# Tail of the attention phase and opening of the second MoE: PV output in two banks, router tail and first chunks re-timed

A Trainium2 kernel in raw Bass, reviewed for correctness before it was run.

## The reference

~~~python
import numpy as np
import jax
import jax.numpy as jnp
def _softmax(x, axis=-1):
    return jax.nn.softmax(x, axis=axis)
def _gelu(x):
    return jax.nn.gelu(x, approximate=True)
def _silu(x):
    return jax.nn.silu(x)
def _sigmoid(x):
    return jax.nn.sigmoid(x)
def _layernorm(x, axis=-1, eps=1e-05):
    m = jnp.mean(x, axis=axis, keepdims=True)
    v = jnp.var(x, axis=axis, keepdims=True)
    return (x - m) / jnp.sqrt(v + eps)
def _scatter_add(tgt, idx, src, axis=0):
    return tgt.at[idx].add(src)
def _segment_sum(src, seg, n):
    return jax.ops.segment_sum(src, seg, n)
kernel_name = 'mk_macaron_d1_jaxref_r8_f9e9f6'
def setup_inputs(seed: int=0):
    np.random.seed(seed)
    _w = jnp.asarray
    def _L0_attn_setup():
        import jax, jax.numpy as jnp
        import numpy as np
        B, S, E = (4, 256, 128)
        HIDDEN = 128
        HEADS = 16
        key = jax.random.key(seed)
        k0, k1, k2, k3, k4 = jax.random.split(key, 5)
        inputs = jax.random.normal(k0, (B, S, E), dtype=jnp.float32)
        W_qkv = jax.random.normal(k1, (E, 3 * HIDDEN), dtype=jnp.float32) * 0.02
        b_qkv = jnp.zeros((3 * HIDDEN,), dtype=jnp.float32)
        W_out = jax.random.normal(k2, (HIDDEN, HIDDEN), dtype=jnp.float32) * 0.02
        b_out = jnp.zeros((HIDDEN,), dtype=jnp.float32)
        return {'inputs': inputs, 'W_qkv': W_qkv, 'b_qkv': b_qkv, 'W_out': W_out, 'b_out': b_out}
    _L0_attn_in = _L0_attn_setup()
    def _L0_ffn_setup():
        import jax, jax.numpy as jnp
        import numpy as np
        HIDDEN = 128
        MOE_FF = 64
        SHARED_FF = 352
        NUM_EXPERTS = 16
        TOP_K = 2
        NORM_TOPK = True
        key = jax.random.key(seed)
        ks = jax.random.split(key, 8)
        s = 0.02
        return {'layer_input': jax.random.normal(ks[0], (1, 256, HIDDEN), dtype=jnp.float32), 'gate_w': jax.random.normal(ks[1], (NUM_EXPERTS, HIDDEN), dtype=jnp.float32) * s, 'w_gate_up': jax.random.normal(ks[2], (NUM_EXPERTS, HIDDEN, 2 * MOE_FF), dtype=jnp.float32) * s, 'w_down': jax.random.normal(ks[3], (NUM_EXPERTS, MOE_FF, HIDDEN), dtype=jnp.float32) * s, 'shared_w_gate': jax.random.normal(ks[4], (SHARED_FF, HIDDEN), dtype=jnp.float32) * s, 'shared_w_up': jax.random.normal(ks[5], (SHARED_FF, HIDDEN), dtype=jnp.float32) * s, 'shared_w_down': jax.random.normal(ks[6], (HIDDEN, SHARED_FF), dtype=jnp.float32) * s, 'shared_gate_w': jax.random.normal(ks[7], (1, HIDDEN), dtype=jnp.float32) * s}
    _L0_ffn_in = _L0_ffn_setup()
    _d = {'L0_attn_inputs': _L0_attn_in['inputs'], 'L0_attn_W_qkv': _L0_attn_in['W_qkv'], 'L0_attn_b_qkv': _L0_attn_in['b_qkv'], 'L0_attn_W_out': _L0_attn_in['W_out'], 'L0_attn_b_out': _L0_attn_in['b_out'], 'L0_ffn_gate_w': _L0_ffn_in['gate_w'], 'L0_ffn_w_gate_up': _L0_ffn_in['w_gate_up'], 'L0_ffn_w_down': _L0_ffn_in['w_down'], 'L0_ffn_shared_w_gate': _L0_ffn_in['shared_w_gate'], 'L0_ffn_shared_w_up': _L0_ffn_in['shared_w_up'], 'L0_ffn_shared_w_down': _L0_ffn_in['shared_w_down'], 'L0_ffn_shared_gate_w': _L0_ffn_in['shared_gate_w']}
    _x0 = _d['L0_attn_inputs']
    _d['L0_attn_inputs'] = jax.random.normal(jax.random.fold_in(jax.random.key(seed), 1), (16, 256, 128), dtype=_x0.dtype)
    del _x0
    return _d
def reference(L0_attn_inputs, L0_attn_W_qkv, L0_attn_b_qkv, L0_attn_W_out, L0_attn_b_out, L0_ffn_gate_w, L0_ffn_w_gate_up, L0_ffn_w_down, L0_ffn_shared_w_gate, L0_ffn_shared_w_up, L0_ffn_shared_w_down, L0_ffn_shared_gate_w):
    def _L0_attn_ref(inputs, W_qkv, b_qkv, W_out, b_out):
        import jax, jax.numpy as jnp
        import numpy as np
        B, S, E = (4, 256, 128)
        HIDDEN = 128
        HEADS = 16
        Bv, Sv, Ev = inputs.shape
        x = inputs @ W_qkv + b_qkv
        x = x.reshape(Bv, HEADS, Sv, -1)
        q, k, v = jnp.split(x, 3, axis=-1)
        scale = (2 * HIDDEN) ** (-0.5)
        qk = jnp.einsum('bhse,bhte->bhst', q, k) * scale
        mask = jnp.triu(jnp.full((Sv, Sv), -jnp.inf, dtype=qk.dtype), k=1)
        attn = jax.nn.softmax(qk + mask, axis=-1)
        sa = jnp.einsum('bhst,bhte->bhse', attn, v).reshape(Bv, Sv, -1)
        return sa @ W_out + b_out
    def _L0_ffn_ref(layer_input, gate_w, w_gate_up, w_down, shared_w_gate, shared_w_up, shared_w_down, shared_gate_w):
        import jax, jax.numpy as jnp
        import numpy as np
        HIDDEN = 128
        MOE_FF = 64
        SHARED_FF = 352
        NUM_EXPERTS = 16
        TOP_K = 2
        NORM_TOPK = True
        B, S, D = layer_input.shape
        x = layer_input.reshape(-1, D)
        N = x.shape[0]
        shared = jax.nn.silu(x @ shared_w_gate.T) * (x @ shared_w_up.T) @ shared_w_down.T
        shared = shared * jax.nn.sigmoid(x @ shared_gate_w.T)
        logits = x @ gate_w.T
        probs = jax.nn.softmax(logits.astype(jnp.float32), axis=-1)
        rw, sel = jax.lax.top_k(probs, TOP_K)
        if NORM_TOPK:
            rw = rw / rw.sum(axis=-1, keepdims=True)
        rw = rw.astype(x.dtype)
        combine = jnp.zeros((N, NUM_EXPERTS), x.dtype).at[jnp.arange(N)[:, None], sel].set(rw)
        gu = jnp.einsum('nd,edf->nef', x, w_gate_up)
        g, h = jnp.split(gu, 2, axis=-1)
        h = jax.nn.silu(g) * h
        expert_out = jnp.einsum('nef,efd,ne->nd', h, w_down, combine)
        out = expert_out + shared
        return out.reshape(B, S, D)
    x = L0_attn_inputs
    x = x + 0.5 * _L0_ffn_ref(_layernorm(x, axis=-1), L0_ffn_gate_w, L0_ffn_w_gate_up, L0_ffn_w_down, L0_ffn_shared_w_gate, L0_ffn_shared_w_up, L0_ffn_shared_w_down, L0_ffn_shared_gate_w)
    x = x + _L0_attn_ref(_layernorm(x, axis=-1), L0_attn_W_qkv, L0_attn_b_qkv, L0_attn_W_out, L0_attn_b_out)
    x = x + 0.5 * _L0_ffn_ref(_layernorm(x, axis=-1), L0_ffn_gate_w, L0_ffn_w_gate_up, L0_ffn_w_down, L0_ffn_shared_w_gate, L0_ffn_shared_w_up, L0_ffn_shared_w_down, L0_ffn_shared_gate_w)
    return x
_drawn_inputs = setup_inputs
def setup_inputs(seed=0):
    import zlib
    import numpy as np
    out = dict(_drawn_inputs(seed))
    spreads = {'L0_attn_b_qkv': (0.0, 0.8), 'L0_attn_b_out': (0.0, 0.1)}
    factors = {'L0_attn_W_qkv': 7.103,
     'L0_attn_W_out': 6.207,
     'L0_ffn_gate_w': 8.0,
     'L0_ffn_w_gate_up': 8.0,
     'L0_ffn_w_down': 8.0,
     'L0_ffn_shared_w_gate': 8.0,
     'L0_ffn_shared_w_up': 8.0,
     'L0_ffn_shared_w_down': 8.0,
     'L0_ffn_shared_gate_w': 8.0}
    for name, (base, spread) in spreads.items():
        noise = np.random.default_rng([zlib.crc32(name.encode()), seed]).standard_normal(out[name].shape)
        drawn = base * np.exp(spread * noise) if base else spread * noise
        out[name] = jnp.asarray(drawn.astype(out[name].dtype))
    for name, factor in factors.items():
        out[name] = (out[name] * factor).astype(out[name].dtype)
    return out
~~~

## The kernel before

This version passed the check below.

Parts that the change does not touch are left out, as marked.

~~~python
from contextlib import ExitStack
import concourse.bass as bass
from concourse import mybir
F32 = mybir.dt.float32
F32R = mybir.dt.float32r
U32 = mybir.dt.uint32
BF16 = mybir.dt.bfloat16
ALU = mybir.AluOpType
ACT = mybir.ActivationFunctionType
AX = mybir.AxisListType
P = 128
BATCH, SEQ, D = 16, 256, 128
TOK = BATCH * SEQ
NT = TOK // P
BT = 4
BLK = BT * P
NBLK = TOK // BLK
EXPERTS, FF, SHARED = 16, 64, 352
NPAIR = EXPERTS * FF // P
NSH = -(-SHARED // P)
NC = NPAIR + NSH
NR = 18
GATE = EXPERTS
EPS = 1e-5
SCALE = (2 * D) ** -0.5
NEG = -(2.0 ** 127)
BIG = 3.0e38
NJ, DH = 16, 8
HT = 16
KD, KM = 3 * DH, 3 * DH + 2
RG = 32
VC = DH + 1
CW = 3 * P
OR = 0
OC = NR
OG, OU, OD = 0, P, 2 * P
OQ = OC + NC * CW
OK, OV, OO = OQ + P, OQ + 2 * P, OQ + 3 * P
WC = OO + P
PIECES = ((0, OC), (OC, OC + CW), (OC + CW, OC + 3 * CW), (OC + 3 * CW, OC + 7 * CW), (OC + 7 * CW, OC + 9 * CW), (OC + 9 * CW, OQ),
          (OQ, WC))
C_PIECES = ((0, 2), (2, 4), (4, 6), (6, NPAIR))
C_PIECES_0 = ((1, 2), (2, 4), (4, 6), (6, NPAIR))
PH = NBLK * NC
LAG = 4
NE, NHELD = NC, 6
OPEN = 23
NA, NH, NSG = 4, 4, 3
NX = 3
HS = 128
LB = 15
LP = LB + 5
NRING = 12
NPR = 4
SP0 = 3 * P
OUT_T = (61, 62, 65, 69)
NOUT = 4
STAGE_T = (10, 13, 14, 15, 16, 17, 21, 22)
ST_T = ((62, 65, 68, 70), (118, 121, 124, 125))
AG_T, XN_T = (76, HS), (84, 135)
XT_T, XB_T = (92, 100, 108, 116), 138
LG_T, IX_T, OH_T, TH_T, WG_T, CT_T = (129, 141), (130, 142), (131, 143), (132, 145), (133, 146), 134
RS_U = (32, 56)
def layer(nc, x_in, w_in, bq_in, bk_in, bv_in, bout_in, ident_in, mask_in, iota_in, out):
    with ExitStack() as ctx:
        def sb(name, shape, dt=F32):
            return ctx.enter_context(nc.sbuf_tensor(name, shape, dt))
        def sem(name):
            return ctx.enter_context(nc.semaphore(name))
        def dram(name, shape):
            return nc.dram_tensor(name, shape, F32, kind="Internal").ap()
        ps = ctx.enter_context(nc.psum_tensor("ps", [P, 8 * BLK], F32))
        def bank(i):
            return ps[:, i * BLK:(i + 1) * BLK]
        G, H, Y, T, R, X = (0, 1), (2, 3), bank(4), bank(5), bank(6), bank(7)
        O = X
        S = bank(3)
# ... lines 78 to 90 left out
        C = cq[:, :].rearrange("p (s c n) -> p s c n", s=2, c=9)
        stage = (cq[:, 0:2 * 2048].rearrange("p (q j t) -> p q j t", q=2, j=NJ),
                 cq[:, 10 * BLK:10 * BLK + 2 * 2048].rearrange("p (q j t) -> p q j t", q=2, j=NJ))
        with ExitStack() as early:
            raw = early.enter_context(nc.sbuf_tensor("raw", [P, WC], F32))
        qo, ko = sb("qo", [P, NRING, SEQ], F32R), sb("ko", [P, NRING, SEQ], F32R)
        with ExitStack() as early:
            act = early.enter_context(nc.sbuf_tensor("act", [P, NA, BLK], F32))
            ah = early.enter_context(nc.sbuf_tensor("ah", [P, NH, BLK], F32R))
            al = early.enter_context(nc.sbuf_tensor("al", [P, NH, BLK], F32R))
        prob = sb("prob", [P, NPR, 12, P])
        with ExitStack() as early:
            held = early.enter_context(nc.sbuf_tensor("held", [P, NHELD, BLK], F32))
        with ExitStack() as early:
            xh2, xl2, qh, ql, kh, kl = [early.enter_context(nc.sbuf_tensor(k, [P, BLK], F32R)) for k in (
                "xh2", "xl2", "qh", "ql", "kh", "kl")]
            vt = early.enter_context(nc.sbuf_tensor("vt", [P, 8, 64], F32))
        ot0, sat, rs_b = sb("ot0", [P, NJ, P]), sb("sat", [P, BLK]), sb("rs_b", [P, BLK])
        after = sb("after", [P, BLK])
        with ExitStack() as early:
            sg = early.enter_context(nc.sbuf_tensor("sg", [P, NSG, BLK], F32))
            y_sb = early.enter_context(nc.sbuf_tensor("y_sb", [P, BLK], F32))
# ... lines 113 to 225 left out
        def pe_xt(e, r, o=X):
# ... lines 227 to 235 left out
            if r == NBLK + 2:
                e.wait_ge(on, 32)
            for t in range(BT):
                ins = e.transpose(o[:, t * P:(t + 1) * P], xn[:, t, :], ident[:, :])
            ins.then_inc(xt, 1)
        def act_xh(e, r):
            e.wait_ge(xt, r + 1)
            if r >= NX:
                e.wait_ge(h_up, NC * (r - NX + 1))
                e.wait_ge(lgp, r - NX + 1)
            e.activation(xh[:, r % NX, :], X, ACT.Copy).then_inc(xhd, 1)
# ... lines 247 to 252 left out
        def logits_tile(e, o, r, t):
            cut = slice(t * P, (t + 1) * P)
            e.matmul(o, xh[:, r % NX, cut], wr[:, :], start=True, stop=False, skip_group_check=True)
            return e.matmul(o[:, 0:NR], xl[:, r % NX, cut], wr[:, 0:NR], start=False, stop=True, skip_group_check=True)
        def pe_logits(e, r, o=R):
            e.wait_ge(xld, r + 1)
            if r == 0:
                e.wait_ge(w_lo[0], 1)
            if r:
                e.wait_ge(cbd, r)
            if 4 <= r < NBLK:
                e.wait_ge(kld, r - 3)
            for t in range(BT):
                ins = logits_tile(e, o[:, t * 2 * NR:(t + 1) * 2 * NR], r, t)
            ins.then_inc(lgp, 1)
        lg = lgs[:, :].rearrange("p (t n) -> p t n", n=NR)
        def parts(r):
            s = scr if NBLK <= r < NBLK + 2 else R[:, 2 * P:2 * P + 196]
            one1, one2, com1 = [s[:, i * 64:(i + 1) * 64].rearrange("p (t n) -> p t n", n=EXPERTS) for i in range(3)]
            return one1, one2, com1, s[:, 192:196].rearrange("p (t n) -> p t n", n=1)
        def dve_logits(e, r, o=R):
            e.wait_ge(lgp, r + 1)
            e.tensor_reduce(lgs[:, :].rearrange("p (t n) -> p t n", n=NR), o[:, 0:BT * 2 * NR].rearrange("p (t k n) -> p t n k", t=BT, k=2),
                            AX.X, ALU.add).then_inc(lgd, 1)
        def dve_top_tile(e, r, t):
            if t == 0:
                e.wait_ge(lgd, r + 1)
                if r:
                    e.wait_ge(thd, r)
                e.tensor_copy(gap[:, :, 1:2], lg[:, :, GATE:GATE + 1])
            ins = e.max(top[:, t, :], lg[:, t, 0:EXPERTS])
            if t == BT - 1:
                ins.then_inc(tp, 1)
# ... lines 286 to 298 left out
        def dve_index(e, r):
            for t in range(BT):
                dve_index_tile(e, r, t)
        def act_tanh(e, r):
            e.wait_ge(gapd, r + 1)
            if r:
# ... lines 305 to 320 left out
        def dve_onehot(e, r):
            for k in range(2):
                dve_onehot_of(e, r, k)
        def weighted(e, r):
            one1, one2, com1, _ = parts(r)
            e.wait_ge(ohd, r + 1)
            e.wait_ge(tanh, r + 1)
            e.tensor_tensor(com1, one1, wgt[:, :, 0:1].to_broadcast([P, BT, EXPERTS]), ALU.mult)
            e.tensor_tensor(com2[:, :, :], one2, wgt[:, :, 1:2].to_broadcast([P, BT, EXPERTS]), ALU.mult).then_inc(cmd, 1)
        def combined(e, r):
            _, _, com1, _ = parts(r)
            e.wait_ge(cmd, r + 1)
# ... lines 333 to 368 left out
        def sp_c_read(e, r):
# ... lines 370 to 373 left out
            elif r == NBLK + 1:
                e.wait_ge(qcp, 32)
                e.wait_ge(kcp, 32)
            elif r >= 2:
                e.wait_ge(scaled, NC * (r - 1))
            s = r % 2
            for i, (lo_c, hi_c) in enumerate(C_PIECES):
# ... lines 381 to 386 left out
        def three(e, o, w0, a_hi, a_lo, first, last):
            e.matmul(o, wh[:, w0:w0 + P], a_hi, start=first, stop=False)
            e.matmul(o, wl[:, w0:w0 + P], a_hi, start=False, stop=False)
            return e.matmul(o, wh[:, w0:w0 + P], a_lo, start=False, stop=last)
        def pe_gate(e, n):
            b, c = n // NC, n % NC
            w0 = OC + c * CW
            if c == 0:
                e.wait_ge(xld, b + 1)
            if b == 0:
                i, parts_done = (1, 1) if c == 0 else (2, 1) if c < 3 else (3, c - 2) if c < 7 else (4, c - 6) if c < 9 else (5, c - 8)
                e.wait_ge(w_lo[i], parts_done)
            if n == PH:
                e.wait_ge(fd, HS)
            if n % PH >= 2:
                e.wait_ge(silu, n - 1)
            three(e, bank(G[n % 2]), w0 + OG, xh[:, b % NX, :], xl[:, b % NX, :], True, True).then_inc(g_up, 1)
        def pe_hidden(e, n):
            b, c = n // NC, n % NC
            w0 = OC + c * CW
            if n == PH:
                e.wait_ge(mld, 16)
            if n == PH + 1:
                e.wait_ge(lgd, NBLK + 2)
            if 2 <= n < NE + 2:
                e.wait_ge(prod, n - 1)
            elif n % PH >= 2:
                e.wait_ge(scaled, n - 1)
            three(e, bank(H[n % 2]), w0 + OU, xh[:, b % NX, :], xl[:, b % NX, :], True, True).then_inc(h_up, 1)
        def pe_up(e, n):
            pe_gate(e, n)
            pe_hidden(e, n)
        def pe_down(e, n):
            b, c = n // NC, n % NC
            e.wait_ge(lo, n + 1)
            if c == 0:
                if b:
                    e.wait_ge(yc, b)
                if b == NBLK:
                    e.wait_ge(ex, 4 * 64)
            three(e, Y, OC + c * CW + OD, ah[:, n % NH, :], al[:, n % NH, :], c == 0, c == NC - 1).then_inc(down, 1)
        def act_silu(e, n):
            e.wait_ge(g_up, n + 1)
            if n >= NSG:
                e.wait_ge(prod, n - NSG + 1)
            if n == PH:
                e.wait_ge(s_wr[0], 64 * 4)
            e.activation(sg[:, n % NSG, :], bank(G[n % 2]), ACT.Silu).then_inc(silu, 1)
        def act_hi(e, n):
            e.wait_ge(scaled, n + 1)
# ... lines 437 to 439 left out
        def dve_prod(e, n):
# ... lines 441 to 444 left out
            h = bank(H[n % 2])
            e.tensor_tensor(held[:, n % NHELD, :] if n < NE else h, sg[:, n % NSG, :], h, ALU.mult).then_inc(prod, 1)
        def dve_scale(e, n):
            b, c = n // NC, n % NC
# ... lines 449 to 451 left out
            for i, (lo_c, _) in enumerate(C_PIECES_0 if b == 0 else C_PIECES):
                if c == lo_c:
                    e.wait_ge(c_rd[b % 2][i], (48 if i == 3 else 32) * (b // 2 + 1))
            if n == PH:
                e.wait_ge(pv, 64)
# ... lines 457 to 466 left out
        def act_y(e, b):
            e.wait_ge(down, NC * (b + 1))
            if b:
                e.wait_ge(yt, b)
            e.activation(y_sb[:, :], Y, ACT.Copy).then_inc(yc, 1)
        def pe_y(e, b):
            e.wait_ge(yc, b + 1)
            e.wait_ge(cTd, min(b + 3, NBLK) if b < NBLK else min(b + 3, 2 * NBLK))
            if b >= NBLK:
                e.wait_ge(xq, min(b - NBLK + 2, NBLK - NOUT))
# ... lines 477 to 584 left out
        def act_ones(e):
            e.wait_ge(scaled, PH)
            e.activation(stage[1][:, 1, :, :], plus[:, 0:1].unsqueeze(2).to_broadcast([P, NJ, P]), ACT.Identity, bias=plus[:, 0:1]).then_inc(onz, 1)
        def pool_bias(e, b):
            e.wait_ge(xnd2, b + 1)
# ... lines 590 to 678 left out
        def dve_ml(e, q, o):
            e.wait_ge(mhd, q + 1)
            e.tensor_tensor(ml[:, q % 2, :], o[0:32, :], mh[:, q % 2, :].bitcast(F32), ALU.subtract).then_inc(mld, 1)
        def send_max(e, q, l):
            e.wait_ge((mhd, mld)[l], q + 1)
            u, src = (4 * q) % NRING, (mh, ml)[l]
            e.dma_start(qo[KD + l::RG, u:u + 4, :].bitcast(F32), src[:, q % 2, :].bitcast(F32)).then_inc(mr[q % 2], 16)
        def pe_weight_mask(e, b):
            k = 2 * b
# ... lines 688 to 690 left out
        def pe_weights(e, b):
# ... lines 692 to 696 left out
            for i in range(2):
                k, r = 2 * b + i, slice(RG * (g0 + i), RG * (g0 + i) + KM)
                if k >= 3 and g0 + i:
                    e.wait_ge(ex, k - 2)
                o = bank(4 + k % 3)[:, 0:3 * P].rearrange("p (c n) -> p c n", c=3)[:, 0:3:2, :]
                e.matmul(o, ko[r, s, 0:P], qo[r, s, :], start=(g0 + i > 0), stop=True,
                         skip_group_check=True, tile_position=(RG * (g0 + i), 0))
            for i in range(2):
                k, r = 2 * b + i, slice(RG * (g0 + i), RG * (g0 + i) + KM)
                e.matmul(bank(4 + k % 3)[:, P:2 * P], ko[r, s, P:2 * P], qo[r, s, P:2 * P], start=(g0 + i > 0), stop=True,
                         skip_group_check=True, tile_position=(RG * (g0 + i), 0)).then_inc(sc, 1)
        def weights_of(v, g):
            return prob[:, v % NPR, 9:12, :] if g == 0 else prob[:, v % NPR, g - 1:g + 6:3, :]
        def act_exp(e, k):
            v, g = k // 4, k % 4
            e.wait_ge(sc, k + 1)
            if g == 0 and v >= NPR:
                e.wait_ge(pv, v - NPR + 1)
            if k == 0:
                e.wait_ge(down, PH)
                e.wait_ge(lo, PH)
            e.activation(weights_of(v, g), bank(4 + k % 3)[:, 0:3 * P].rearrange("p (c n) -> p c n", c=3), ACT.Exp).then_inc(ex, 1)
        def pool_causal(e, v):
            e.wait_ge(ex, 4 * v + 4)
            w = prob[:, v % NPR, 0:6, :].rearrange("p k (j t) -> p k j t", t=8)
            e.affine_select(out=w, in_=w, compare_op=ALU.is_ge, fill=0.0, base=0,
                            pattern=[[0, 6], [1, NJ], [HT, 8]], channel_multiplier=-1).then_inc(cz, 1)
        def pe_pv(e, v):
            b, u = v // 8, v % 8
            e.wait_ge(cz, v + 1)
            if u == 0:
                e.wait_ge(l_v[b % 3], 16 * (b // 3 + 1))
            if v % 2 == 0:
                e.wait_ge(on, v // 2)
            if v == 0:
                e.wait_ge(vhd, NBLK)
            c0 = (v % 2) * SEQ
            for part in range(2):
                for g in range(4):
                    o = O[RG * g:RG * g + VC, c0 + part * P:c0 + SEQ]
                    w = weights_of(v, g)[:, 0:3:2, :] if part == 0 else weights_of(v, g)[:, 1, :]
                    ins = e.matmul(o, vsb[:, b % 3, :, g * 16 + 2 * u + part], w, start=(part == 0), stop=(part == 1),
                                   skip_group_check=True, tile_position=(0, RG * g))
            ins.then_inc(pv, 1)
        def dve_ot(e, k):
            b, t0 = k // 4, (k % 4) * 2 * HT
            e.wait_ge(pv, 2 * k + 2)
            if k == 4:
                e.wait_ge(q_wr, 48 * NBLK)
            if k % 4 == 0 and b >= 2:
                e.wait_ge(s_wr[b % 2], 64 * (b // 2))
            e.tensor_copy(ot[b % 2][:, :, t0:t0 + 2 * HT].rearrange("p j (k t) -> p k j t", t=8),
                          O.rearrange("p (k j t) -> p k j t", j=NJ, t=8)).then_inc(on, 1)
        def sp_sums_read(e, b):
            e.wait_ge(on, 4 * b + 4)
            if b:
                e.wait_ge(r_wr, 32 * b)
            e.dma_start(sums[:, :], ot[b % 2][DH::RG, :, :].rearrange("g j (h f) -> g (j h) f", f=64)).then_inc(s_rd, 16)
        def sp_s_write(e, b):
            e.wait_ge(on, 4 * b + 4)
            for g in range(4):
                e.dma_start(s_d[b].rearrange("r (j g t) -> g r j t", j=NJ, g=4)[g], ot[b % 2][RG * g:RG * g + DH, :, :]).then_inc(s_wr[b % 2], 16)
        def sp_sat_read(e, b):
            if b:
                e.wait_ge(sald, b)
            else:
                e.wait_ge(k_wr, 48 * NBLK)
            e.wait_ge(s_wr[b % 2], 64 * (b // 2 + 1))
            e.dma_start(sat[:, :], s_d[b].rearrange("e (j n) -> j e n", j=NJ)).then_inc(a_rd, 16)
        def dve_recip(e, b):
            e.wait_ge(s_rd, 16 * (b + 1))
# ... lines 768 to 772 left out
        def sp_r_read(e, b):
            e.wait_ge(r_wr, 32 * (b + 1))
            if b:
                e.wait_ge(nmd, b)
            e.dma_start(rs_b[:, :], r_d[b].unsqueeze(1).to_broadcast([NJ, DH, BLK])).then_inc(r_rd, 16)
        def pool_norm(e, b):
            e.wait_ge(r_rd, 16 * (b + 1))
# ... lines 780 to 789 left out
        def out_tiles(b):
            return 4 * min(b, NOUT) + max(b - NOUT, 0)
        def pe_out_tile(e, o, b, t):
            if t == 0:
# ... lines 794 to 796 left out
            e.matmul(o, sah[:, cut], wl[:, OO:OO + P], start=False, stop=False)
            return e.matmul(o, sal[:, cut], wh[:, OO:OO + P], start=False, stop=True)
        def dve_out_tile(e, o, b, t):
            return e.tensor_tensor(xtile(b, t), o, xtile(b, t), ALU.add)
        def pe_out_block(e, b):
            if b == NOUT:
                e.wait_ge(ex, 256)
                e.wait_ge(cTd, NBLK + 2)
            else:
                e.wait_ge(cTd, NBLK + b - NOUT + 2)
            for t in range(BT):
                ins = pe_out_tile(e, T[:, t * P:(t + 1) * P], b, t)
            ins.then_inc(op, 1)
        def dve_out_block(e, b):
            e.wait_ge(op, out_tiles(b + 1))
            e.wait_ge(bod, b + 1)
            e.tensor_tensor(xblk(b), T.rearrange("p (t d) -> p t d", d=P), xblk(b), ALU.add).then_inc(xq, 1)
        def spare_op(t):
            if t % 8 == 2 and t >= 10:
                return "max", (t - 10) // 8, 0
            for b in range(NOUT):
                if t - 16 * b in OUT_T:
                    return "out", b, OUT_T.index(t - 16 * b)
            if t in XT_T:
                return "xt", NBLK, XT_T.index(t)
            return None, 0, 0
        def spare_place(t):
            return bank(2 * (t % 2))[:, SP0:SP0 + P]
        def pe_spare(e, t):
            what, b, k = spare_op(t)
            o = spare_place(t)
            if what == "max":
                e.wait_ge(rmd, b + 1)
                ins = e.transpose(o[0:32, :], rm[:, b % 2, :], ident[:, :])
                if t > HS:
                    ins.then_inc(sn, 1)
            if what == "out":
# ... lines 834 to 840 left out
        def dve_spare(e, t):
            what, b, k = spare_op(t)
            o, cut = spare_place(t), slice(k * P, (k + 1) * P)
            if what == "max":
                dve_mh(e, b, o)
                dve_ml(e, b, o)
# ... lines 847 to 849 left out
            if what == "xt":
                e.tensor_copy(xh[:, b % NX, cut], o).then_inc(xhd if k == BT - 1 else xht, 1)
                if k == BT - 1:
                    e.wait_ge(xhd, b + 1)
                else:
                    e.wait_ge(xht, k + 1)
                ins = e.tensor_tensor(xl[:, b % NX, cut], o, xh[:, b % NX, cut].bitcast(F32), ALU.subtract)
                if k == BT - 1:
                    ins.then_inc(xld, 1)
        def pe_keep_clock(e, o):
            e.matmul(o, identb[:, :], maskb[:, :], start=True, stop=True)
        def x_load(e, i):
            lo_t, hi_t = ((0, 4), (4, 8), (8, 16), (16, 32))[i]
            e.dma_start(x[:, lo_t:hi_t, :], x_in[lo_t * P:hi_t * P, :].rearrange("(t p) d -> p t d", p=P)).then_inc(x_ld[i], 16)
        TEND = 2 * 63 + LP + 4
        def leads(n):
            b = n // NC
            return b + 2 if (b + 2) // NBLK == b // NBLK else None
        with nc.Block() as block:
            @block.tensor
            def _(e):
                def moe_step(n):
                    m, s = n // PH, n % PH
                    b, c = n // NC, n % NC
                    lead = leads(n)
                    if m == 0 or s >= 2:
                        pe_up(e, n)
                    if m == 0 and b >= 2 and c == 0:
                        pe_xt2(e, b - 2)
                    if s >= LAG:
                        pe_down(e, n - LAG)
                    if c == 1 and (s > NC or m == 1) and b + 1 < (m + 1) * NBLK:
                        pe_ct(e, b + 1)
                    if m == 0 and b >= 2:
                        if c == 1:
                            pe_q(e, b - 2)
                        if c == 2:
                            pe_k(e, b - 2)
                        if c == 3:
                            pe_v(e, b - 2)
                    if m == 1 and b < NBLK + 4 and c == 3:
                        pe_out_block(e, b - NBLK + NOUT)
                    if c == 5 and b % NBLK:
                        pe_y(e, b - 1)
# ... lines 894 to 898 left out
                for _ in range(23):
                    pe_keep_clock(e, Y)
                pe_xt(e, 0)
                for _ in range(5):
                    pe_keep_clock(e, Y)
                pe_logits(e, 0)
                pe_up(e, 0)
# ... lines 906 to 960 left out
                for t in range(TEND):
# ... lines 962 to 976 left out
                    if 8 <= t < 14:
                        for _ in range(3 if t < 10 else 2):
                            pe_keep_clock(e, Y)
                    if t == LB:
                        e.wait_ge(xup, NBLK)
                    if 2 <= t < HS + 3:
                        e.wait_ge(fd, min(t - 1, HS))
                    if t < HS + 3:
                        pe_spare(e, t)
                    if t < HS:
                        pe_masks(e, t)
                        if 14 <= t < 22:
                            pe_masks(e, t)
                    if 0 <= t - LB < HS and (t - LB) % 2 == 0:
                        pe_weight_mask(e, t - LB)
                    if t < HS:
                        pe_scores(e, t)
                    if t == 0:
                        pe_xt2(e, NBLK - 2)
                        e.wait_ge(xup, NBLK - 1)
                        pe_keep_clock(e, T)
                    if t == 12:
                        pe_xt2(e, NBLK - 1)
                    if t == 14:
                        pe_q(e, NBLK - 1)
                    if t == 16:
                        pe_k(e, NBLK - 1)
                    if t == 18:
                        pe_v(e, NBLK - 1)
                    if 0 <= t - LB < HS:
                        pe_weights(e, t - LB)
                    if t >= LP and (t - LP) % 2 == 0 and (t - LP) // 2 < 64:
                        pe_pv(e, (t - LP) // 2)
                    if t == HS + 6:
                        pe_gate(e, PH)
                    elif t == HS + 10:
                        pe_hidden(e, PH)
                    elif HS <= t < HS + 14:
                        pe_keep_clock(e, bank(1))
                        if t < HS + 2:
                            pe_keep_clock(e, bank(1))
                    if t in LG_T:
                        pe_logits(e, NBLK + LG_T.index(t), S)
                    if t == CT_T:
                        pe_ct(e, NBLK, S)
                    if t == XB_T:
                        pe_xt(e, NBLK + 1, S)
                    if t == HS + 14:
                        pe_gate(e, PH + 1)
                    elif t == HS + 18:
                        pe_hidden(e, PH + 1)
                for n in range(PH, 2 * PH):
                    moe_step(n)
                for n in range(2 * PH - LAG, 2 * PH):
                    pe_down(e, n)
                pe_y(e, 2 * NBLK - 1)
            @block.scalar
            def _(e):
                x_load(e, 0)
                x_load(e, 1)
                def w_part(i):
                    cut = slice(*PIECES[i])
                    e.wait_ge(w_ld[i], 16)
                    if i == 0:
                        e.activation(wr[:, 0:NR], raw[:, cut], ACT.Copy).then_inc(w_hi, 1)
                    elif i < 6:
                        e.activation(wh[:, cut], raw[:, cut], ACT.Copy).then_inc(w_hi, 1)
                    else:
                        e.activation(wh[:, OQ:OK], raw[:, OQ:OK], ACT.Copy, scale=SCALE)
                        e.activation(wh[:, OK:], raw[:, OK:], ACT.Copy).then_inc(w_hi, 1)
# ... lines 1047 to 1051 left out
                def moe_step(n):
                    m, s = n // PH, n % PH
                    b, c = n // NC, n % NC
                    lead = leads(n)
                    if c == 4 and b % NBLK:
                        act_y(e, b - 1)
                    act_silu(e, n)
                    if s >= 2:
                        act_hi(e, n - 2)
                    if m == 0 and b >= 2:
                        if c == 0:
                            act_xh2(e, b - 2)
                        if c == 1:
                            act_qh(e, b - 2)
                        if c == 2:
                            act_kh(e, b - 2)
                    if c == 2 and (s > NC or m == 1) and b + 1 < (m + 1) * NBLK:
                        act_ct(e, b + 1)
                    if n == PH - 2:
                        act_q_order(e, 0)
                    if n in (PH + 4, PH + NC + 4, PH + 2 * NC + 4):
                        act_sah(e, b - NBLK + 5)
                    if m == 0 and c >= 9 and b >= 1:
                        act_xn2_half(e, b - 1, c - 9)
                    if lead:
                        if 3 <= c <= 5:
                            act_xn_tile(e, lead, c - 3)
                        if c == 5:
                            act_xn_tile(e, lead, 3)
                        if c == 7:
                            act_xh(e, lead)
                        if c == 10:
                            act_tanh(e, lead)
                e.wait_ge(pre, 2)
                e.activation(spare2[:, 0:1], half[0:1, 0:1], ACT.Silu)
# ... lines 1087 to 1094 left out
                act_silu(e, 0)
                act_tanh(e, 0)
                act_silu(e, 1)
                w_part(5)
# ... lines 1099 to 1155 left out
                act_silu(e, 22)
                act_tanh(e, 3)
                act_xh2(e, 0)
                for n in range(OPEN, PH):
# ... lines 1160 to 1163 left out
                for t in range(TEND):
# ... lines 1165 to 1176 left out
                    if t == 16:
                        act_kh(e, NBLK - 1)
                    if t % 4 == 0 and t // 4 + 1 < 32 and t != 16:
                        act_q_order(e, t // 4 + 1)
                    if t == 0:
                        act_ones(e)
                    if t == 7:
                        act_v(e, NBLK - 2)
                    if t == 8:
                        e.activation(spare2[:, 2:3], half[0:1, 0:1], ACT.Exp)
                    if 0 <= t - XN_T[0] < BT:
                        act_xn_tile(e, NBLK, t - XN_T[0])
                    for r in range(2):
                        if t == TH_T[r]:
                            act_tanh(e, NBLK + r)
                    for b in range(NOUT + 1):
                        if t == 16 * b + 56:
                            act_sah(e, b)
                    if 0 <= t - LB < HS:
                        act_exp(e, 2 * (t - LB))
                        act_exp(e, 2 * (t - LB) + 1)
                    if t == 16:
                        act_q_order(e, 5)
                    for l in range(2):
                        if t % 8 == 3 + l and 0 < (t - 11) // 8 < 16:
                            send_max(e, (t - 11) // 8, l)
                e.activation(spare2[:, 1:2], half[0:1, 0:1], ACT.Silu)
                for n in range(PH, 2 * PH):
                    moe_step(n)
                act_hi(e, 2 * PH - 2)
                act_hi(e, 2 * PH - 1)
                act_y(e, 2 * NBLK - 1)
            @block.vector
            def _(e):
                def w_part(i):
                    cut = slice(*PIECES[i])
                    e.wait_ge(w_hi, i + 1)
                    if i == 0:
                        e.tensor_tensor(wr[:, NR:], raw[:, cut], wr[:, 0:NR].bitcast(F32), ALU.subtract).then_inc(w_lo[0], 1)
                    else:
                        e.tensor_tensor(wl[:, cut], raw[:, cut], wh[:, cut].bitcast(F32), ALU.subtract).then_inc(w_lo[i], 1)
                def w_attention(k):
                    if k == 0:
                        e.wait_ge(w_hi, 7)
                        e.scalar_tensor_tensor(wl[:, OQ:OK], raw[:, OQ:OK], SCALE, wh[:, OQ:OK].bitcast(F32), ALU.mult, ALU.subtract).then_inc(w_lo[6], 1)
                    else:
                        e.tensor_tensor(wl[:, OK:], raw[:, OK:], wh[:, OK:].bitcast(F32), ALU.subtract).then_inc(w_lo[6], 1)
                def moe_step(n):
                    m, s = n // PH, n % PH
                    b, c = n // NC, n % NC
                    lead = leads(n)
                    dve_prod(e, n)
# ... lines 1229 to 1232 left out
                        w_attention(1)
                    if m == 0 and b >= 2:
                        if c == 0:
                            dve_xl2(e, b - 2)
                        if c == 2:
                            dve_ql(e, b - 2)
                        if c == 3:
                            dve_kl(e, b - 2)
                        if c == 4:
                            dve_v(e, b - 2)
                    if n == PH + 5:
                        dve_recip(e, 7)
                    if c == 0 and s >= NC and b + 1 < (m + 1) * NBLK:
                        weighted(e, b + 1)
                        combined(e, b + 1)
                    if m == 1 and c == 4 and b < NBLK + 4:
                        dve_out_block(e, b - NBLK + NOUT)
                    if c == 6 and b % NBLK:
                        dve_x(e, b - 1)
                    if m == 0 and b >= 1 and c == 8:
                        dve_aggr2(e, b - 1)
                        dve_veps2(e, b - 1)
                    if lead:
                        if c == 0:
                            dve_stats(e, lead)
# ... lines 1258 to 1376 left out
                for t in range(TEND):
# ... lines 1378 to 1393 left out
                    if t == 17:
                        dve_kl(e, NBLK - 1)
                    if t == 19:
                        dve_v(e, NBLK - 1)
                    if t >= LP + 3 and (t - LP - 3) % 4 == 0 and (t - LP - 3) // 4 < 32:
                        dve_ot(e, (t - LP - 3) // 4)
                    if t % 8 == 0 and 0 < t <= HS:
                        dve_pairs(e, t // 8 - 1)
                    if t < HS:
                        e.wait_ge(sn, t + 1)
                        dve_spare(e, t)
                        dve_max(e, t).then_inc(fd, 1)
                    if t == HS + 2:
                        e.wait_ge(sn, HS + 1)
                        dve_spare(e, t)
                    for b in range(7):
                        if t == 16 * b + 41:
                            dve_recip(e, b)
                    for r in range(2):
                        if t in ST_T[r]:
                            dve_stats_tile(e, NBLK + r, ST_T[r].index(t))
                        if t == AG_T[r]:
                            dve_aggr(e, NBLK + r)
                            dve_veps(e, NBLK + r)
                        if t == LG_T[r]:
                            dve_logits(e, NBLK + r, S)
                            dve_top(e, NBLK + r)
                        if t == IX_T[r]:
                            dve_index(e, NBLK + r)
                        if t == OH_T[r]:
                            dve_onehot(e, NBLK + r)
                        if t == WG_T[r]:
                            weighted(e, NBLK + r)
                            combined(e, NBLK + r)
                    if t == XN_T[1]:
                        dve_xn(e, NBLK + 1)
                    if t == CT_T:
                        dve_ct(e, NBLK, S)
                    if t == XB_T:
                        dve_xh(e, NBLK + 1)
                        dve_xl(e, NBLK + 1, S)
                for n in range(PH, 2 * PH):
                    moe_step(n)
                dve_x(e, 2 * NBLK - 1)
            @block.gpsimd
            def _(e):
# ... lines 1440 to 1443 left out
                def moe_step(n):
                    m, s = n // PH, n % PH
                    b, c = n // NC, n % NC
                    if n == PH - 2:
                        pool_k_order(e, 0)
# ... lines 1449 to 1454 left out
                    if m == 0 and b >= 2 and c == 1:
                        pool_bias(e, b - 2)
                    if n in (PH + 1, PH + NC + 1):
                        pool_bias(e, b - 2)
                    if n == 7 * NC + 1:
                        e.wait_ge(scaled, 7 * NC)
                        e.memset(stage[0][:, 1, :, :], 1.0).then_inc(onz, 1)
                    if n in (PH + 6, PH + NC + 6, PH + 2 * NC + 6):
# ... lines 1463 to 1621 left out
def kernel(**inputs):
# ... lines 1623 to 1646 left out
    bout = _np.tile(f["attn_b_out"], (P, 1))
    arrays = {
        "x": f["attn_inputs"].reshape(TOK, D), "w": w, "bq": b3[0].reshape(D, 1), "bk": b3[1].reshape(D, 1),
        "bv": b3[2].reshape(D, 1), "bout": bout, "ident": _np.eye(P, dtype=_np.float32),
        "mask": _np.concatenate([late, late, late.T, late.T], axis=1), "iota": _np.tile(_np.arange(EXPERTS, dtype=_np.float32), (P, BT)),
# ... lines 1652 to 1654 left out
    args = [nc.dram_tensor(k, v.shape, _mybir.dt.from_np(v.dtype), kind="ExternalInput").ap() for k, v in arrays.items()]
    out = nc.dram_tensor("out", (TOK, D), _mybir.dt.float32, kind="ExternalOutput").ap()
# ... lines 1657 to 1660 left out
~~~

## The change

The end of the attention phase is shortened by letting the last four PV pairs alternate between bank 2 and bank 7, so that PE does not wait for each copy-out. The last row-max transpose moves one step earlier. Block 8's one-hot scratch moves into the spare columns of bank 3. Block 9's tanh and weighting move out of the attention loop into the first steps of the second MoE, and its combine transpose and copy move two steps later there, where their latency should hide under the gate and hidden matmuls.

~~~diff
--- before.py
+++ after.py
@@ -52,15 +52,16 @@
 LP = LB + 5
 NRING = 12
 NPR = 4
 SP0 = 3 * P
+TWO = 28
 OUT_T = (61, 62, 65, 69)
 NOUT = 4
 STAGE_T = (10, 13, 14, 15, 16, 17, 21, 22)
 ST_T = ((62, 65, 68, 70), (118, 121, 124, 125))
 AG_T, XN_T = (76, HS), (84, 135)
 XT_T, XB_T = (92, 100, 108, 116), 138
-LG_T, IX_T, OH_T, TH_T, WG_T, CT_T = (129, 141), (130, 142), (131, 143), (132, 145), (133, 146), 134
+LG_T, IX_T, OH_T, TH_T, WG_T, CT_T = (129, 141), (130, 142), (131, 143), 132, 133, 134
 RS_U = (32, 56)
 def layer(nc, x_in, w_in, bq_in, bk_in, bv_in, bout_in, ident_in, mask_in, iota_in, out):
     with ExitStack() as ctx:
         def sb(name, shape, dt=F32):
@@ -266,9 +267,9 @@
                 ins = logits_tile(e, o[:, t * 2 * NR:(t + 1) * 2 * NR], r, t)
             ins.then_inc(lgp, 1)
         lg = lgs[:, :].rearrange("p (t n) -> p t n", n=NR)
         def parts(r):
-            s = scr if NBLK <= r < NBLK + 2 else R[:, 2 * P:2 * P + 196]
+            s = scr if r == NBLK + 1 else (S if r == NBLK else R)[:, 2 * P:2 * P + 196]
             one1, one2, com1 = [s[:, i * 64:(i + 1) * 64].rearrange("p (t n) -> p t n", n=EXPERTS) for i in range(3)]
             return one1, one2, com1, s[:, 192:196].rearrange("p (t n) -> p t n", n=1)
         def dve_logits(e, r, o=R):
             e.wait_ge(lgp, r + 1)
@@ -405,8 +406,9 @@
             b, c = n // NC, n % NC
             w0 = OC + c * CW
             if n == PH:
                 e.wait_ge(mld, 16)
+                e.wait_ge(on, 31)
             if n == PH + 1:
                 e.wait_ge(lgd, NBLK + 2)
             if 2 <= n < NE + 2:
                 e.wait_ge(prod, n - 1)
@@ -720,21 +722,25 @@
             e.wait_ge(ex, 4 * v + 4)
             w = prob[:, v % NPR, 0:6, :].rearrange("p k (j t) -> p k j t", t=8)
             e.affine_select(out=w, in_=w, compare_op=ALU.is_ge, fill=0.0, base=0,
                             pattern=[[0, 6], [1, NJ], [HT, 8]], channel_multiplier=-1).then_inc(cz, 1)
+        def pair_bank(k):
+            return bank(2) if k >= TWO and (k - TWO) % 2 == 0 else O
         def pe_pv(e, v):
             b, u = v // 8, v % 8
             e.wait_ge(cz, v + 1)
             if u == 0:
                 e.wait_ge(l_v[b % 3], 16 * (b // 3 + 1))
             if v % 2 == 0:
-                e.wait_ge(on, v // 2)
+                e.wait_ge(on, v // 2 - (1 if v // 2 >= TWO else 0))
+            if v // 2 == TWO:
+                e.wait_ge(mld, 16)
             if v == 0:
                 e.wait_ge(vhd, NBLK)
             c0 = (v % 2) * SEQ
             for part in range(2):
                 for g in range(4):
-                    o = O[RG * g:RG * g + VC, c0 + part * P:c0 + SEQ]
+                    o = pair_bank(v // 2)[RG * g:RG * g + VC, c0 + part * P:c0 + SEQ]
                     w = weights_of(v, g)[:, 0:3:2, :] if part == 0 else weights_of(v, g)[:, 1, :]
                     ins = e.matmul(o, vsb[:, b % 3, :, g * 16 + 2 * u + part], w, start=(part == 0), stop=(part == 1),
                                    skip_group_check=True, tile_position=(0, RG * g))
             ins.then_inc(pv, 1)
@@ -745,9 +751,9 @@
                 e.wait_ge(q_wr, 48 * NBLK)
             if k % 4 == 0 and b >= 2:
                 e.wait_ge(s_wr[b % 2], 64 * (b // 2))
             e.tensor_copy(ot[b % 2][:, :, t0:t0 + 2 * HT].rearrange("p j (k t) -> p k j t", t=8),
-                          O.rearrange("p (k j t) -> p k j t", j=NJ, t=8)).then_inc(on, 1)
+                          pair_bank(k).rearrange("p (k j t) -> p k j t", j=NJ, t=8)).then_inc(on, 1)
         def sp_sums_read(e, b):
             e.wait_ge(on, 4 * b + 4)
             if b:
                 e.wait_ge(r_wr, 32 * b)
@@ -811,10 +817,12 @@
             e.wait_ge(op, out_tiles(b + 1))
             e.wait_ge(bod, b + 1)
             e.tensor_tensor(xblk(b), T.rearrange("p (t d) -> p t d", d=P), xblk(b), ALU.add).then_inc(xq, 1)
         def spare_op(t):
-            if t % 8 == 2 and t >= 10:
+            if t % 8 == 2 and 10 <= t < HS:
                 return "max", (t - 10) // 8, 0
+            if t == HS + 1:
+                return "max", HS // 8 - 1, 0
             for b in range(NOUT):
                 if t - 16 * b in OUT_T:
                     return "out", b, OUT_T.index(t - 16 * b)
             if t in XT_T:
@@ -877,9 +885,9 @@
                     if m == 0 and b >= 2 and c == 0:
                         pe_xt2(e, b - 2)
                     if s >= LAG:
                         pe_down(e, n - LAG)
-                    if c == 1 and (s > NC or m == 1) and b + 1 < (m + 1) * NBLK:
+                    if c == (3 if b == NBLK else 1) and (s > NC or m == 1) and b + 1 < (m + 1) * NBLK:
                         pe_ct(e, b + 1)
                     if m == 0 and b >= 2:
                         if c == 1:
                             pe_q(e, b - 2)
@@ -1008,23 +1016,20 @@
                     if t >= LP and (t - LP) % 2 == 0 and (t - LP) // 2 < 64:
                         pe_pv(e, (t - LP) // 2)
                     if t == HS + 6:
                         pe_gate(e, PH)
-                    elif t == HS + 10:
-                        pe_hidden(e, PH)
-                    elif HS <= t < HS + 14:
+                    if t == HS + 10:
+                        pe_gate(e, PH + 1)
+                    if HS <= t < HS + 2:
                         pe_keep_clock(e, bank(1))
-                        if t < HS + 2:
-                            pe_keep_clock(e, bank(1))
                     if t in LG_T:
                         pe_logits(e, NBLK + LG_T.index(t), S)
                     if t == CT_T:
                         pe_ct(e, NBLK, S)
                     if t == XB_T:
                         pe_xt(e, NBLK + 1, S)
-                    if t == HS + 14:
-                        pe_gate(e, PH + 1)
-                    elif t == HS + 18:
+                    if t == HS + 18:
+                        pe_hidden(e, PH)
                         pe_hidden(e, PH + 1)
                 for n in range(PH, 2 * PH):
                     moe_step(n)
                 for n in range(2 * PH - LAG, 2 * PH):
@@ -1064,9 +1069,11 @@
                         if c == 1:
                             act_qh(e, b - 2)
                         if c == 2:
                             act_kh(e, b - 2)
-                    if c == 2 and (s > NC or m == 1) and b + 1 < (m + 1) * NBLK:
+                    if n == PH + 1:
+                        act_tanh(e, NBLK + 1)
+                    if c == (4 if b == NBLK else 2) and (s > NC or m == 1) and b + 1 < (m + 1) * NBLK:
                         act_ct(e, b + 1)
                     if n == PH - 2:
                         act_q_order(e, 0)
                     if n in (PH + 4, PH + NC + 4, PH + 2 * NC + 4):
@@ -1185,11 +1192,10 @@
                     if t == 8:
                         e.activation(spare2[:, 2:3], half[0:1, 0:1], ACT.Exp)
                     if 0 <= t - XN_T[0] < BT:
                         act_xn_tile(e, NBLK, t - XN_T[0])
-                    for r in range(2):
-                        if t == TH_T[r]:
-                            act_tanh(e, NBLK + r)
+                    if t == TH_T:
+                        act_tanh(e, NBLK)
                     for b in range(NOUT + 1):
                         if t == 16 * b + 56:
                             act_sah(e, b)
                     if 0 <= t - LB < HS:
@@ -1197,10 +1203,12 @@
                         act_exp(e, 2 * (t - LB) + 1)
                     if t == 16:
                         act_q_order(e, 5)
                     for l in range(2):
-                        if t % 8 == 3 + l and 0 < (t - 11) // 8 < 16:
+                        if t % 8 == 3 + l and 0 < (t - 11) // 8 < 15:
                             send_max(e, (t - 11) // 8, l)
+                        if t == HS + 2 + l:
+                            send_max(e, HS // 8 - 1, l)
                 e.activation(spare2[:, 1:2], half[0:1, 0:1], ACT.Silu)
                 for n in range(PH, 2 * PH):
                     moe_step(n)
                 act_hi(e, 2 * PH - 2)
@@ -1241,8 +1249,11 @@
                         if c == 4:
                             dve_v(e, b - 2)
                     if n == PH + 5:
                         dve_recip(e, 7)
+                    if n == PH + 2:
+                        weighted(e, NBLK + 1)
+                        combined(e, NBLK + 1)
                     if c == 0 and s >= NC and b + 1 < (m + 1) * NBLK:
                         weighted(e, b + 1)
                         combined(e, b + 1)
                     if m == 1 and c == 4 and b < NBLK + 4:
@@ -1402,9 +1413,9 @@
                     if t < HS:
                         e.wait_ge(sn, t + 1)
                         dve_spare(e, t)
                         dve_max(e, t).then_inc(fd, 1)
-                    if t == HS + 2:
+                    if t == HS + 1:
                         e.wait_ge(sn, HS + 1)
                         dve_spare(e, t)
                     for b in range(7):
                         if t == 16 * b + 41:
@@ -1421,11 +1432,11 @@
                         if t == IX_T[r]:
                             dve_index(e, NBLK + r)
                         if t == OH_T[r]:
                             dve_onehot(e, NBLK + r)
-                        if t == WG_T[r]:
-                            weighted(e, NBLK + r)
-                            combined(e, NBLK + r)
+                    if t == WG_T:
+                        weighted(e, NBLK)
+                        combined(e, NBLK)
                     if t == XN_T[1]:
                         dve_xn(e, NBLK + 1)
                     if t == CT_T:
                         dve_ct(e, NBLK, S)
~~~

## The check

The check is the build for the chip, then a run in the instruction-level simulator with its race detector on. The run must end, and the outputs must be finite and agree with the reference within bounds. The ways it can end:

A. it passes
B. a data race: two accesses to the same memory (SBUF, PSUM or DRAM) that nothing orders, a PSUM bank conflict among them
C. a semaphore race: a wait that different increments can meet, or an increment or clear that is not ordered with a wait and can change what the wait sees
D. deadlock or hang: instructions wait on each other for ever, whether the build finds the cycle, the simulator stops, or the run times out
E. NaN or inf turns up in an output or on the way
F. wrong values: finite, but they differ from the reference by more than the check allows
G. a read of memory that was never written or still holds another tile's data, or an access out of bounds
H. the build refuses the kernel: no space, an operand or instruction that the hardware rules do not allow, or a check of the builder such as low-precision accumulation
I. the chip stops the program with an error

## The review, before the run

Constants: `NBLK` = 8, `NC` = 11, `PH` = 88, `HS` = 128, `LP` = 20.

**PV in two banks.** `pair_bank` gives pairs 28 and 30 bank 2, and pairs 29 and 31 bank 7.
- Pair 28 waits `on` 27 and `mld` 16. The latter follows the last spare read of bank 2 and, in DVE order, every `dve_max`.
- Pair 29 waits `on` 28, so pair 27 has left bank 7.
- Pair 30 waits `on` 29 and pair 31 waits `on` 30. Each is the copy of the same bank's previous pair.
- `pe_hidden(PH)` writes bank 2 after `e.wait_ge(on, 31)`, which covers pair 30. Its producer is `dve_ot(30)` at t = 143, fed by PV 61 at t = 142, and PE waits only at t = 146. Safe.

**Last max.** `spare_op(129)` is now max 15, in bank 2.
- PE has waited `fd` 128 by then. `dve_pairs(15)` runs on DVE at t = 128, before DVE waits `sn` 129.
- `send_max(15)` moves to ACT t = 130 and 131. The `< 15` bound stops a second send. The ring rows it overwrites belong to units 48–51, whose weights were consumed by t = 118. Safe.

**Scratch in bank 3.** `parts(8)` uses S columns 256–451; logits use columns 0–143.
- PE touches bank 3 again only at `pe_ct(8, S)`, t = 134, which needs the result of `combined(8)`.
- `weighted` takes one PSUM input per instruction, within the Trainium skill's PSUM page limit for VectorE.
- `parts(9)` keeps `scr`, so its one-hots survive until n = 90.

**Gate and hidden order.** `g_up` and `h_up` still count n = 88, then 89. `pe_gate(89)` at t = 138 writes bank 1, last written by PE itself. `pe_hidden(89)` still waits `lgd` 10.

**Tanh and weighting of block 9.** ACT runs tanh at n = 89 after `act_silu(89)`. DVE runs `weighted(9)` and `combined(9)` at n = 90. PE needs the result at n = 91. No cycle in this part.

**Combine transpose of block 9: least trusted.** Three program orders meet here.
- PE, n = 91 (b = 8, c = 3): `pe_up(91)`, then `pe_ct(9)`, then in the same step `pe_out_block(e, b - NBLK + NOUT)` = block 4. That takes the `b == NOUT` branch and executes `e.wait_ge(cTd, NBLK + 2)`, which is 10.
- `cTd` counts one per combine copy. `pe_y` waits `min(b + 3, NBLK)` in the first MoE and at most 16 in the second, and there are 16 copies. Blocks 0–8 supply 9, so the tenth is `act_ct(9)`.
- ACT now calls `act_ct(9)` under `c == (4 if b == NBLK else 2)`, so at n = 92. In that step `act_silu(e, n)` comes first and executes `e.wait_ge(g_up, n + 1)`, which is 93.
- `g_up` is incremented once per `pe_gate`. With PE in step 91 it stands at 92. The increment to 93 is `pe_gate(92)`, in PE's `moe_step(92)`, behind `pe_out_block(4)`.

PE therefore waits at n = 91 for ACT's n = 92 copy, while ACT waits at n = 92 for PE's n = 92 gate. Only n = 88 and 89 have gates issued ahead in the attention loop. The only copy placed elsewhere in this tail is `dve_ct` for block 8.

The old schedule had `pe_ct(9)` at n = 89 and `act_ct(9)` at n = 90. `act_silu(90)` needed no gate after `pe_gate(90)`, so `cTd` could reach 10 without anything PE issues in step 91. Both calls moved by two steps, but `pe_out_block(4)` stayed at c = 3.

The waits are plain semaphore comparisons between in-order streams, so timing cannot rescue this. The left-out lines of PE's step stand after these calls and cannot issue `pe_gate(92)` before the blocked wait. DVE, Pool and SP then stall behind `g_up`, `h_up` and `cTd`.

**Numerics.** No arithmetic changes. `dve_ot` also copies rows PV does not write, but bank 2 holds finite earlier matmul results there.

Chances: A 4%, B 3%, C 1%, D 89%, E 0.5%, F 1%, G 0.5%, H 0.5%, I 0.5%.

Forecast: D

## The result

The version deadlocked.

~~~text
DeadlockException: Deadlock detected!
simulate(): machine quiescent with 5 timeline(s) still parked — deadlock:
  core 0 I-11028: parked on SemWait { wait: SyncWait { sync_type: semaphore, id: 133, ant_name: Some("hi"), wait_mode: sem_ge_imm, wait_value: Some(91), wait_reg: None }, receive_overhead_ns: 8 }
  core 0 I-11908: parked on SemWait { wait: SyncWait { sync_type: semaphore, id: 159, ant_name: Some("cTd"), wait_mode: sem_ge_imm, wait_value: Some(10), wait_reg: None }, receive_overhead_ns: 0 }
  core 0 I-4176: parked on SemWait { wait: SyncWait { sync_type: semaphore, id: 159, ant_name: Some("cTd"), wait_mode: sem_ge_imm, wait_value: Some(10), wait_reg: None }, receive_overhead_ns: 12 }
  core 0 I-7078: parked on SemWait { wait: SyncWait { sync_type: semaphore, id: 128, ant_name: Some("g_up"), wait_mode: sem_ge_imm, wait_value: Some(93), wait_reg: None }, receive_overhead_ns: 4 }
  core 0 I-9556: parked on SemWait { wait: SyncWait { sync_type: semaphore, id: 130, ant_name: Some("silu"), wait_mode: sem_ge_imm, wait_value: Some(93), wait_reg: None }, receive_overhead_ns: 11 }
  Core 0: PE waits for ACT, ACT waits for PE.
  Core 0: PE is stuck at I-4176 (EventSemaphore, just before kernel.py:802): cTd (Sem159) is 9 and must be >= 10. ACT I-7085 (Activation, kernel.py:354) would add 1, but comes 5 instructions after I-7078, where ACT is stuck; 6 more instructions would add to it.
  Core 0: ACT is stuck at I-7078 (EventSemaphore, just before kernel.py:436): g_up (Sem128) is 92 and must be >= 93. PE I-4192 (Matmult, kernel.py:391) would add 1, but comes 15 instructions after I-4176, where PE is stuck; 83 more instructions would add to it.
  Core 0: DVE is stuck at I-9556 (EventSemaphore, just before kernel.py:448): silu (Sem130) is 92 and must be >= 93. ACT I-7079 (Activation, kernel.py:436) would add 1, but comes 1 instruction after I-7078, where ACT is stuck; 83 more instructions would add to it.
  Core 0: SP is stuck at I-11908 (DMACopy, kernel.py:369): cTd (Sem159) is 9 and must be >= 10. ACT I-7085 (Activation, kernel.py:354) would add 1, but comes 5 instructions after I-7078, where ACT is stuck; 6 more instructions would add to it.
  Core 0: PL is stuck at I-11028 (EventSemaphore, just before kernel.py:468): hi (Sem133) is 90 and must be >= 91. ACT I-7082 (Activation, kernel.py:441) would add 1, but comes 3 instructions after I-7078, where ACT is stuck; 85 more instructions would add to it.
~~~

## The repair

A later version passed the same check. Against the failing version:

~~~diff
--- before.py
+++ after.py
@@ -880,19 +880,19 @@
                     m, s = n // PH, n % PH
                     b, c = n // NC, n % NC
                     lead = leads(n)
                     if m == 0 or s >= 2:
                         pe_up(e, n)
                     if m == 0 and b >= 2 and c == 0:
                         pe_xt2(e, b - 2)
                     if s >= LAG:
                         pe_down(e, n - LAG)
-                    if c == (3 if b == NBLK else 1) and (s > NC or m == 1) and b + 1 < (m + 1) * NBLK:
+                    if c == (2 if b == NBLK else 1) and (s > NC or m == 1) and b + 1 < (m + 1) * NBLK:
                         pe_ct(e, b + 1)
                     if m == 0 and b >= 2:
                         if c == 1:
                             pe_q(e, b - 2)
                         if c == 2:
                             pe_k(e, b - 2)
                         if c == 3:
                             pe_v(e, b - 2)
                     if m == 1 and b < NBLK + 4 and c == 3:
@@ -1066,19 +1066,19 @@
                     if m == 0 and b >= 2:
                         if c == 0:
                             act_xh2(e, b - 2)
                         if c == 1:
                             act_qh(e, b - 2)
                         if c == 2:
                             act_kh(e, b - 2)
                     if n == PH + 1:
                         act_tanh(e, NBLK + 1)
-                    if c == (4 if b == NBLK else 2) and (s > NC or m == 1) and b + 1 < (m + 1) * NBLK:
+                    if c == (3 if b == NBLK else 2) and (s > NC or m == 1) and b + 1 < (m + 1) * NBLK:
                         act_ct(e, b + 1)
                     if n == PH - 2:
                         act_q_order(e, 0)
                     if n in (PH + 4, PH + NC + 4, PH + 2 * NC + 4):
                         act_sah(e, b - NBLK + 5)
                     if m == 0 and c >= 9 and b >= 1:
                         act_xn2_half(e, b - 1, c - 9)
                     if lead:
                         if 3 <= c <= 5:
@@ -1244,19 +1244,19 @@
                             dve_xl2(e, b - 2)
                         if c == 2:
                             dve_ql(e, b - 2)
                         if c == 3:
                             dve_kl(e, b - 2)
                         if c == 4:
                             dve_v(e, b - 2)
                     if n == PH + 5:
                         dve_recip(e, 7)
-                    if n == PH + 2:
+                    if n == PH + 1:
                         weighted(e, NBLK + 1)
                         combined(e, NBLK + 1)
                     if c == 0 and s >= NC and b + 1 < (m + 1) * NBLK:
                         weighted(e, b + 1)
                         combined(e, b + 1)
                     if m == 1 and c == 4 and b < NBLK + 4:
                         dve_out_block(e, b - NBLK + NOUT)
                     if c == 6 and b % NBLK:
                         dve_x(e, b - 1)
~~~

## Which parts matter

Each of these was run through the same check:

- only the part of the repair at lines 889 to 889 (from `if c == (3 if b == NBLK else 1) and (s > NC or m == 1) and b + 1 < (m `) of the failing version: deadlocked, as before
- only the part of the repair at lines 1075 to 1075 (from `if c == (4 if b == NBLK else 2) and (s > NC or m == 1) and b + 1 < (m `) of the failing version: passed the check
- only the part of the repair at lines 1253 to 1253 (from `if n == PH + 2:`) of the failing version: deadlocked, as before

## Why

The fault is an ordering cycle between PE and ACT at the opening of the second MoE, over the combine copy of block 9.

Counts: `NBLK` is 8, `NC` is 11 and `PH` is 88, so n = 91 is b = 8, c = 3 and n = 92 is b = 8, c = 4.

PE in code order, step n = 91:
- `pe_up(e, n)` issues `pe_gate(91)`, which brings `g_up` to 92.
- `pe_ct(e, b + 1)` runs for block 9, under `if c == (3 if b == NBLK else 1)`.
- `pe_out_block(e, b - NBLK + NOUT)` runs with b = 4 inside the function. Its `b == NOUT` branch executes `e.wait_ge(cTd, NBLK + 2)`, a wait for 10.
- Only step 92 would issue `pe_gate(92)`, the increment of `g_up` to 93.

ACT in code order, step n = 92:
- `act_silu(e, n)` executes `e.wait_ge(g_up, n + 1)`, a wait for 93.
- `act_hi(e, n - 2)` follows.
- `act_ct(e, b + 1)` follows, now under `if c == (4 if b == NBLK else 2)`. This is the copy that would bring `cTd` from 9 to 10.

So PE, standing in step 91, needs a copy that ACT holds behind its step 92 wait. ACT's wait needs a gate that PE holds behind its step 91 wait.

The tool reports the same numbers. `cTd` is 9 and must be 10, and the ACT instruction that adds to it comes 5 after the one where ACT is stuck. `g_up` is 92 and must be 93, and the PE matmul that adds to it comes 15 after the one where PE is stuck.

The other three engines are victims. DVE waits for `silu` 93, which `act_silu(92)` gives. Pool waits for `hi` 91, which `act_hi(90)` in ACT's step 92 gives. SP waits for `cTd` 10.

Before the change `act_ct(9)` ran at c = 2, step 90. There the highest `g_up` ACT needed before the copy was 91, from `pe_gate(90)`, so the copy did not depend on anything PE issued after `pe_out_block(4)`.

The repair that decides is the ACT line, `if c == (3 if b == NBLK else 2)`. Run alone, it passed. ACT then copies in step 91, after `act_silu(91)`. That waits for `g_up` 92, which `pe_gate(91)` supplies. PE issues both that gate and `pe_ct(9)` before the `cTd` wait, so the copy no longer stands behind a gate that PE issues after that wait. This cures the order and does not merely silence the check: no wait or increment was removed or altered.

The other two parts do not remove the fault. Moving `pe_ct(9)` to c = 2 alone still deadlocked, because ACT's copy stayed behind `g_up` 93. Moving `weighted` and `combined` to `n == PH + 1` alone deadlocked for the same reason. They start the chain one step earlier, and the full repair with them passes, but the cycle does not pass through those lines.

The evidence does not settle whether any timing is gained or lost by those two moves. Leaving the ACT line and moving `pe_out_block(4)` later instead was not run.

## On a chip

It would very likely hang on a chip too, since both waits are plain semaphore waits in in-order streams and neither producer can be reached; the run would end in an execution timeout. This rests on the code and on the Trainium skill's page on debugging hangs, which names unsatisfiable semaphore waits as a usual cause; no chip run is shown.

## The review in hindsight

The review was right, and for PE and ACT it named the same waits and values that the tool later printed. The deciding step was to write out each engine's order within one trip: "In that step `act_silu(e, n)` comes first and executes `e.wait_ge(g_up, n + 1)`, which is 93", set against PE still in step 91 with `g_up` at 92. Counting `cTd` to nine copies from blocks 0–8 made the wait for 10 exact.

Two points were loose. "DVE, Pool and SP then stall behind `g_up`, `h_up` and `cTd`" names the direct wait of SP alone: the tool shows DVE on `silu` 93 and Pool on `hi` 91, which are behind `g_up` at one remove, and no engine on `h_up`. Both follow from `act_silu(92)` and the `act_hi(e, n - 2)` behind it being held.

The sentence "Both calls moved by two steps, but `pe_out_block(4)` stayed at c = 3" is true, but puts the two moves on one footing. The runs show that bringing the ACT copy forward one step is enough here and moving `pe_ct(9)` alone is not: `pe_ct(9)` at c = 3 still stands before `pe_out_block(4)` in PE's step, and the run that left it there passed.

## What to carry to other kernels

When a producer call is moved to a later trip of a pipelined loop, find every wait on its semaphore, including those in functions the change does not touch, and place each by trip and by position within the trip. Then list the waits that now stand ahead of the moved call on its own engine, and check that none of them needs, directly or through another engine, an instruction that stands behind one of the waits whose count needs the moved call's increment. One step can be the whole margin: here the copy at c = 3 passed and at c = 4 deadlocked.
